# A change to a kernel

A Trainium2 kernel in raw Bass. Each change is traced through the code before it is run; then its result is given, and at the end why.

## The kernel

This version passes the check below. Parts that the changes do not touch are left out, as marked.

~~~python
from contextlib import ExitStack
import concourse.bass as bass
from concourse import mybir
F32 = mybir.dt.float32
F16 = mybir.dt.float16
BF16 = mybir.dt.bfloat16
I32 = mybir.dt.int32
ALU = mybir.AluOpType
ACT = mybir.ActivationFunctionType
AX = mybir.AxisListType
N = 3125
E = 53125
D = 64
HID = 128
P = 128
# ... lines 16 to 24 left out
ROUNDS = -(-NC // 4)
# ... lines 26 to 35 left out
PS = 8
# ... lines 37 to 43 left out
LOW = 2048.0
NOWHERE = 4000
NO_KEY = 512
GW = 64
GROUPS = T // G
EARLY = 3 * 4 * P + 12
HALVES = (slice(0, 12), slice(12, NC))
PIECES = (slice(0, 7), slice(7, 13), slice(13, 19), slice(19, NC))
BANKS = tuple(slice(4 * k, min(4 * k + 4, NC)) for k in range(ROUNDS))
THR = SUBS * NC
FILLS = 9
IT1 = 12
NB = (T - IT1 * Q * G) // (2 * PS)
T1 = IT1 * Q * G
SC = PS * PW
SS = 16
KEYS = 3224
SUMS1 = Q * IT1 + PS * NB
assert NB == IT1 + 2 and NB % 2 == 0
assert PAIRS == PS * ITB and AW % 2 == 0 and AW >= WIDE and THR >= NC
GP = 125
PASS_DEG, PASS_L0, PASS_L1, PASS_L2, PASS_L3 = 0, 1, 4, 5, 6
NPASS = 7
def general_path(nc, sem, base_row, x, src, dst, edge_attr, edge_weight, w1, b1, w2s, w2n, mw1, mb1, mw2, mb2,
                 nw1, nb1, nw2, nb2, ln_scale, ln_offset, out):
    with ExitStack() as ctx:
        def sb(name, shape, dt=F32):
            return ctx.enter_context(nc.sbuf_tensor(name, shape, dt))
# ... lines 72 to 82 left out
        ident = sb("general_ident", [P, P])
# ... lines 84 to 107 left out
        xs = sb("general_xs", [GP, NC, D])
        hs = sb("general_hs", [GP, NC, D])
        cur = sb("general_cur", [GP, NC, D])
        tmp = sb("general_tmp", [GP, NC, D])
        total = sb("general_total", [GP, NC, D])
# ... lines 113 to 116 left out
        dinv0 = sb("general_dinv0", [GP, NC])
        dinv0sq = sb("general_dinv0sq", [GP, NC])
        dinv1 = sb("general_dinv1", [GP, NC])
        rdeg = sb("general_rdeg", [GP, NC])
# ... lines 121 to 125 left out
        X = sb("general_X", [P, Q, G, 2 * D])
# ... lines 127 to 135 left out
        big = ctx.enter_context(nc.psum_tensor("general_big", [P, 4, 512], F32))
        seg = ctx.enter_context(nc.psum_tensor("general_seg", [P, 4, 512], F32))
        big_nodes = big[:, :, :].rearrange("p a b -> p (a b)")[0:GP, 0:NC * D].rearrange("p (c d) -> p c d", d=D)
        ld_edges, ld_x, ld_w = sem("ld_edges"), sem("ld_x"), sem("ld_w")
        fills = sem("fills")
# ... lines 141 to 164 left out
        ev = sem
        def on_sync(sp):
            sp.dma_start(xs[:, :, :], x.rearrange("(p c) d -> p c d", c=NC)).then_inc(ld_x, 16)
# ... lines 168 to 185 left out
            sp.wait_ge(fills, 7)
            sp.dma_start(pr_table[N:N + W, :], ident[:, :]).then_inc(ev("pr_stored"), 16)
            for k in range(6):
                sp.wait_ge(table_ready, k + 1)
                sp.dma_start(table.rearrange("(p c) d -> p c d", c=NC), cur[:, :, :]).then_inc(table_stored, 16)
# ... lines 191 to 194 left out
            def l3_loads(it, q, base, edges):
# ... lines 196 to 207 left out
                _, nodes = nc.values_load_multi_w_load_instructions(
                    base_row[0:1, bass.ds(base, G)], engines=[sp.engine], min_val=0, max_val=N - 1,
                    skip_runtime_bounds_check_because="dst holds node numbers")
                for j in range(G):
                    sp.dma_start(prw[:, q, j, :], pr_table[bass.ds(nodes[j], W), :]).then_inc(prw_loaded[q], 16)
# ... lines 213 to 218 left out
            sp.dma_start(out.rearrange("(p c) d -> p c d", c=NC), xs[:, :, :]).then_inc(ev("out_stored"), 16)
            sp.wait_ge(ev("out_stored"), 16)
        def on_gpsimd(pool):
# ... lines 222 to 224 left out
            pool.memset(ident[:, :], 0.0).then_inc(pool_chain, 1)
# ... lines 226 to 228 left out
            pool.affine_select(out=ident[:, :], in_=ident[:, :], compare_op=ALU.not_equal, fill=1.0,
                               base=0, pattern=[[-1, P]], channel_multiplier=1).then_inc(fills, 1)
            pool.tensor_copy(iota_row[:, :], iota_i[:, :]).then_inc(fills, 1)
            pool.tensor_copy(iota_p[:, :], iota_ip[:, :]).then_inc(fills, 1)
            pool.memset(ones_row[:, :], 1.0).then_inc(fills, 1)
            pool.memset(neg_half[:, :], -0.5).then_inc(fills, 1)
            pool.memset(ow[:, :, :, :], 1.0).then_inc(fills, 1)
            pool.memset(X[:, :, :, :], 0.0).then_inc(fills, 1)
# ... lines 237 to 239 left out
            def gathers(g):
                pool.wait_ge(table_stored, 16 * (g + 1))
                with pool.Fori(0, IT) as it:
                    for q in range(Q):
                        pool.wait_ge(idx_ready[q], g * IT + it + 1)
                        pool.wait_ge(seg_done[q], 1 + (g + 1) * IT + it)
                        pool.sem_inc(gathers_begun, 1)
# ... lines 247 to 250 left out
            pool.wait_ge(fills, 7)
# ... lines 252 to 263 left out
        def evacuate_h(act, layer):
            for k in range(ROUNDS):
                chunks = min(4, NC - 4 * k)
                act.wait_ge(ev(f"h_ps_{layer}"), k + 1)
                nc.scalar.copy(h_t[:, 4 * k:4 * k + chunks, :],
                               seg[0:D, k % 4, 0:chunks * GP].rearrange("d (c p) -> d c p", p=GP)).then_inc(ev(f"h_t_{layer}"), 1)
        def on_scalar(act):
            for free in x_t_ready + hid_ready + msg_ready:
                act.sem_inc(free, 1)
            def copy_idx(n, g, it, q):
                act.wait_ge(seg_done[q], 1 + n)
                nc.scalar.copy(idx[:, q, :], src_i[:, bass.ds(it * (Q * G) + q * G, G)]).then_inc(idx_ready[q], 1)
            act.wait_ge(ev("edge_cols"), 3)
            act.wait_ge(fills, 7)
            with act.Fori(0, IT) as it:
                for q in range(Q):
                    act.wait_ge(seg_done[q], 1 + it)
                    nc.scalar.copy(ow[:, q, :, 1], wcol[:, bass.ds(it * (Q * G) + q * G, G)]).then_inc(ev(f"ow_ready{q}"), 1)
# ... lines 282 to 295 left out
            act.sem_inc(ev("pr_ready"), 1)
            with act.Fori(0, IT) as it:
                for q in range(Q):
                    copy_idx(PASS_L3 * IT + it, 5, it, q)
                for s in range(Q + 2):
                    if s < Q:
# ... lines 302 to 304 left out
                        nc.scalar.copy(x_t[:, r, :], big[:, r, :]).then_inc(x_t_ready[r], 1)
                    if 1 <= s <= Q:
# ... lines 307 to 309 left out
                        nc.scalar.activation(hid_t[:, r, :], big[:, 2 + r, :], ACT.Relu, bias=mb1_sb[:, 0:1]).then_inc(hid_ready[r], 1)
# ... lines 311 to 320 left out
            for k in range(ROUNDS):
# ... lines 322 to 325 left out
                nc.scalar.activation(y1_t[:, k % 2, 0:cols], seg[:, k % 4, 0:cols], ACT.Relu, bias=nb1_sb[:, 0:1]).then_inc(ev("y1_ready"), 1)
        def on_tensor(pe):
            for free in seg_done + hid_done + msg_done:
                pe.sem_inc(free, 1)
# ... lines 330 to 359 left out
            pe.wait_ge(fills, 7)
# ... lines 361 to 368 left out
            nc.tensor.transpose(big[0:D, 3, D:2 * D], w2n_sb[:, :], ident[0:D, 0:D]).then_inc(ev("w2_ps"), 1)
# ... lines 370 to 375 left out
            rows = lambda q, j: X[:, q, j, 0:D]
            for g in range(3):
                edge_pass((g + 1) * IT, rows, wait_rows(g))
                turn_acc.passes = g + 2
                turn_acc(f"sum_ps{g}")
            edge_pass(PASS_L1 * IT, rows, wait_rows(3))
# ... lines 382 to 399 left out
            edge_pass(PASS_L2 * IT, rows, wait_rows(4))
# ... lines 401 to 475 left out
        def on_vector(dve):
            dve.sem_inc(acc_step, Q * G)
            links = [0]
            pows = [0]
            def link(op):
                links[0] += 1
                op.then_inc(dve_chain, 1)
                dve.wait_ge(dve_chain, links[0])
            def per_node(v):
                return v[:, :].rearrange("p (c a) -> p c a", a=1).broadcast_to([GP, NC, D])
# ... lines 486 to 504 left out
            def edge_pass(n, weighted=False, acc=acc_t, rows=D, l3=False):
                with dve.Fori(0, IT) as it:
# ... lines 507 to 520 left out
                    for q in range(Q):
                        base = it * (Q * G) + q * G
                        bank = q % 2 if l3 else q
                        _, nodes = nc.values_load_multi_w_load_instructions(
# ... lines 525 to 527 left out
                        for j in range(G):
                            dve.wait_ge(acc_step, Q * G + n * T + base + j)
                            window = acc[:, bass.ds(nodes[j], W)]
                            dve.tensor_tensor(window, window, seg[0:rows, bank, j * W:(j + 1) * W], ALU.add).then_inc(acc_step, 1)
# ... lines 532 to 535 left out
            dve.tensor_copy(drel[:, :], big[:, 0, :]).then_inc(ev("edge_cols"), 1)
            dve.tensor_copy(src_i[:, :], big[:, 1, :]).then_inc(ev("edge_cols"), 1)
            dve.tensor_copy(wcol[:, :], big[:, 2, :]).then_inc(ev("edge_cols"), 1)
            dve.wait_ge(ev("edge_cols"), 3)
            dve.wait_ge(ev("w2_ps"), 1)
            dve.tensor_copy(w2s_t[:, :], big[0:D, 3, 0:D]).then_inc(ev("w2_t"), 1)
            dve.tensor_copy(w2n_t[:, :], big[0:D, 3, D:2 * D]).then_inc(ev("w2_t"), 1)
            dve.wait_ge(ev("w2_t"), 2)
            dve.wait_ge(ld_x, 16)
            dve.wait_ge(fills, 7)
# ... lines 546 to 551 left out
            dve.tensor_copy(st_a[:, :], rdeg[:, :]).then_inc(rstd_in, 1)
# ... lines 553 to 566 left out
            for g in range(3):
                clear_acc()
                dve.sem_inc(table_ready, 1)
                edge_pass(PASS_L0 + g)
                dve.wait_ge(ev(f"sum_ps{g}"), 1)
                link(dve.tensor_tensor(tmp[:, :, :], big_nodes, per_node(dinv0), ALU.mult))
                link(dve.tensor_tensor(total[:, :, :], total[:, :, :], tmp[:, :, :], ALU.add))
                if g < 2:
                    dve.wait_ge(table_stored, 16 * (g + 1))
                    link(dve.tensor_tensor(cur[:, :, :], big_nodes, per_node(dinv0sq), ALU.mult))
            link(dve.tensor_scalar(total[:, :, :], total[:, :, :], 0.25, None, ALU.mult))
            link(dve.tensor_tensor(xs[:, :, :], xs[:, :, :], total[:, :, :], ALU.add))
            pre_ln()
            link(dve.tensor_tensor(cur[:, :, :], hs[:, :, :], per_node(dinv1), ALU.mult))
            clear_acc()
            dve.sem_inc(table_ready, 1)
# ... lines 583 to 585 left out
            dve.tensor_tensor(cur[:, :, :], cur[:, :, :], big_nodes, ALU.add).then_inc(ev("conv1_in"), 1)
            for k in range(ROUNDS):
                chunks = min(4, NC - 4 * k)
                dve.wait_ge(ev("conv1_ps"), k + 1)
                dve.tensor_copy(h_t[:, 4 * k:4 * k + chunks, :],
                                seg[0:D, k % 4, 0:chunks * GP].rearrange("d (c p) -> d c p", p=GP)).then_inc(ev("conv1_t"), 1)
            dve.wait_ge(ev("conv1_out"), 1)
            link(dve.tensor_tensor(tmp[:, :, :], big_nodes, per_node(dinv1), ALU.mult))
            link(dve.tensor_tensor(tmp[:, :, :], tmp[:, :, :], per_feature(b1_bc), ALU.add))
            link(dve.scalar_tensor_tensor(xs[:, :, :], tmp[:, :, :], 0.0, xs[:, :, :], ALU.max, ALU.add))
            pre_ln()
            link(dve.tensor_copy(cur[:, :, :], hs[:, :, :]))
            clear_acc()
            dve.sem_inc(table_ready, 1)
            dve.sem_inc(ev("h_L2"), 1)
            dve.wait_ge(ev("self_out"), 1)
            dve.tensor_copy(total[:, :, :], big_nodes).then_inc(ev("self_kept"), 1)
            edge_pass(PASS_L2)
            dve.wait_ge(ev("self_kept"), 1)
            link(dve.tensor_tensor(xs[:, :, :], xs[:, :, :], total[:, :, :], ALU.add))
            dve.wait_ge(ev("neigh_out"), 1)
            link(dve.tensor_tensor(tmp[:, :, :], big_nodes, per_node(rdeg), ALU.mult))
            link(dve.tensor_tensor(xs[:, :, :], xs[:, :, :], tmp[:, :, :], ALU.add))
            pre_ln()
            dve.wait_ge(table_stored, 16 * 5)
            link(dve.tensor_copy(cur[:, :, :], hs[:, :, :]))
            clear_acc()
            dve.sem_inc(table_ready, 1)
            dve.sem_inc(ev("h_L3"), 1)
            edge_pass(PASS_L3, l3=True)
            dve.wait_ge(ev("y1_used"), ROUNDS)
            link(dve.tensor_tensor(total[:, :, :], big_nodes, per_feature(nb2_bc), ALU.add))
            normalize(cur[:, :, :], total[:, :, :])
            link(dve.tensor_tensor(cur[:, :, :], cur[:, :, :], per_feature(scale_bc), ALU.mult))
            link(dve.tensor_tensor(cur[:, :, :], cur[:, :, :], per_feature(offset_bc), ALU.add))
            link(dve.tensor_tensor(hs[:, :, :], hs[:, :, :], cur[:, :, :], ALU.add))
            dve.tensor_tensor(xs[:, :, :], xs[:, :, :], hs[:, :, :], ALU.add).then_inc(ev("out_ready"), 1)
        return {'sync': on_sync, 'gpsimd': on_gpsimd, 'scalar': on_scalar, 'tensor': on_tensor, 'vector': on_vector}
def dense_path(nc, sem, base_row, pair_row, x, src, dst, edge_attr, edge_weight, w1, b1, w2s, w2n, mw1, mb1, mw2, mb2,
               nw1, nb1, nw2, nb2, ln_scale, ln_offset, out):
    with ExitStack() as ctx:
        def sb(name, shape, dt=F32):
            return ctx.enter_context(nc.sbuf_tensor(name, shape, dt))
# ... lines 629 to 652 left out
        wcol = sb("wcol", [P, TK])
        ident = sb("ident", [P, P])
        iota_p = sb("iota_p", [P, 1])
        iota_8 = sb("iota_8", [P, P, 8], F16)
# ... lines 657 to 663 stand in the diff
        xs = sb("xs", [P, NC, D])
        cur = sb("cur", [P, NC, D])
        pair = sb("pair", [P, NC * 2 * D])
        acc_mem = sb("acc_mem", [P, (8 * PC + 2 * 8 * P + 4 * TK) // 2])
# ... lines 668 to 672 left out
        dinv0 = sb("dinv0", [P, NC])
        dinv0sq = sb("dinv0sq", [P, NC])
        dinv1 = sb("dinv1", [P, NC])
        rdeg = sb("rdeg", [P, NC])
# ... lines 677 to 686 left out
        total = pair[:, NC * D:2 * NC * D].rearrange("p (c d) -> p c d", d=D)
# ... lines 688 to 691 left out
        nb = h_nb[:, :, 0:D]
# ... lines 693 to 705 left out
        sums_t = acc_mem[:, half // 2:half // 2 + 2 * 4 * P].rearrange("p (r e) -> p r e", r=2)
        acc_t = acc_mem[0:D, :]
        h_t = acc_mem[D:2 * D, 0:NPAD]
        cur_h = cur[:, :, :].rearrange("p c d -> p (c d)").bitcast(F16)
# ... lines 710 to 713 left out
        X = carve("l3", Q * G * 2 * D).rearrange("p (q j d) -> p q j d", q=Q, j=G)
# ... lines 715 to 755 left out
        big = ctx.enter_context(nc.psum_tensor("big", [P, 4, 512], F32))
        seg = ctx.enter_context(nc.psum_tensor("seg", [P, 4, 512], F32))
        big_nodes = big[:, :, :].rearrange("p a b -> p (a b)")[:, 0:NC * D].rearrange("p (c d) -> p c d", d=D)
        banks = [big[:, b, :] for b in range(4)] + [seg[:, b, :] for b in range(4)]
        ld_edges, ld_x, ld_w, ld_l3 = sem("dense_ld_edges"), sem("dense_ld_x"), sem("dense_ld_w"), sem("ld_l3")
        fills = sem("dense_fills")
# ... lines 762 to 782 left out
        dve_chain = sem("dve_chain")
        pool_chain = sem("pool_chain")
        table_ready, table_stored = sem("table_ready"), sem("table_stored")
        gathers_begun = sem("gathers_begun")
# ... lines 787 to 793 stand in the diff
            _, v = nc.values_load_multi_w_load_instructions(
                row[0:1, bass.ds(at, n)], engines=[eng.engine], min_val=0, max_val=top,
                skip_runtime_bounds_check_because="node or tile numbers, bounded where they were made")
            return v
# ... lines 798 to 802 left out
        def load_edges(sp):
# ... lines 804 to 811 left out
            sp.dma_start(xs[:, 0:NC - 1, :], x[0:(NC - 1) * P, :].rearrange("(c p) d -> p c d", p=P)).then_inc(ld_x, 16)
            sp.wait_ge(ev("x_padded"), 1)
            sp.dma_start(xs[0:LASTN, NC - 1, :], x[(NC - 1) * P:N, :]).then_inc(ld_x, 16)
# ... lines 815 to 817 left out
        def early_done(eng):
# ... lines 819 to 822 left out
            eng.wait_ge(fills, FILLS)
        def load_bases(act):
# ... lines 825 to 835 left out
            act.wait_ge(fills, FILLS - 1)
            nc.scalar.copy(st_d[:, 0:1], ones[:, :]).then_inc(fills, 1)
        def on_sync(sp):
# ... lines 839 to 842 left out
            sp.wait_ge(fills, FILLS)
            sp.dma_start(pr_table[NPAD:NPAD + GW, :], ident[0:GW, :]).then_inc(ev("pr_stored"), 16)
            sp.wait_ge(window_kept, PAIRS + 4)
            sp.dma_start(spill, A[:, SS:NC, :]).then_inc(ev("spilled"), 16)
            for k, cols in enumerate(HALVES):
                sp.wait_ge(table_ready, k + 1)
                sp.dma_start(table_nodes[:, cols, :], cur[:, cols, :]).then_inc(table_stored, 16)
# ... lines 850 to 871 left out
            def l3_loads(it, q, base, edges):
                sp.wait_ge(hid_done[q % 2], 1 + 2 * it + q // 2)
                if edges == G * P:
                    sp.dma_start(X[:, q, :, D:2 * D],
                                 edge_attr[bass.ds(base * P, G * P), :].rearrange("(j e) d -> e j d", e=P)).then_inc(edges_loaded[q], 16)
                else:
                    whole = edges // P
                    sp.dma_start(X[:, q, 0:whole, D:2 * D],
                                 edge_attr[base * P:(base + whole) * P, :].rearrange("(j e) d -> e j d", e=P)).then_inc(tail_loaded, 16)
                    sp.wait_ge(tail_loaded, 16)
                    sp.dma_start(X[0:edges - whole * P, q, whole, D:2 * D],
# ... lines 883 to 891 left out
            for k, cols in enumerate(HALVES):
                sp.wait_ge(ev("out_ready"), k + 1)
                whole = min(cols.stop, NC - 1)
                sp.dma_start(out[cols.start * P:whole * P, :].rearrange("(c p) d -> p c d", p=P), xs[:, cols.start:whole, :]).then_inc(ev("out_stored"), 16)
            sp.dma_start(out[(NC - 1) * P:N, :], xs[0:LASTN, NC - 1, :]).then_inc(ev("out_stored"), 16)
            sp.wait_ge(ev("out_stored"), 48)
        def pad_edges(pool):
# ... lines 899 to 904 left out
            pool.memset(xs[:, NC - 1, :], 0.0).then_inc(ev("x_padded"), 1)
            pool.memset(ident[:, :], 0.0).then_inc(ev("ident_cleared"), 1)
            pool.wait_ge(ev("ident_cleared"), 1)
            pool.affine_select(out=ident[:, :], in_=ident[:, :], compare_op=ALU.not_equal, fill=1.0,
                               base=0, pattern=[[-1, P]], channel_multiplier=1).then_inc(fills, 1)
            for tile, pattern, per_partition in (
                    (starts, [[SUB, THR]], 0), (iota_p[:, :], [[1, 1]], 1), (iota_8[:, :, :], [[1, P], [0, 8]], 0),
                    (iota_r[:, :], [[1, PC]], 0), (chunk_start[:, :], [[P, NC]], 0)):
                pool.iota(tile, pattern, base=0, channel_multiplier=per_partition,
                          allow_small_or_imprecise_dtypes=True).then_inc(fills, 1)
            pool.memset(ones[:, :], 1.0).then_inc(fills, 1)
            pool.memset(hot_l[:, 1, :, :], 0.0).then_inc(fills, 1)
        def on_gpsimd(pool):
            pool_links = [0]
            def pool_link(op):
                pool_links[0] += 1
                op.then_inc(pool_chain, 1)
                pool.wait_ge(pool_chain, pool_links[0])
            def gathers(g, rows, slot_free):
                pool.wait_ge(table_stored, 32 * (g + 1))
                with pool.Fori(0, (IT1, IT)[g]) as it:
                    for q in range(Q):
                        pool.wait_ge(idx_ready[q], g * IT1 + it + 1)
                        slot_free(it, q)
                        pool.sem_inc(gathers_begun, 1)
                        for j in range(G):
                            pool.indirect_dma_start(
                                out=rows[:, q, j, 0:D], out_offset=None, in_=table,
# ... lines 933 to 946 left out
            pool.tensor_tensor(total, xs[:, :, :], per_node(st_c), ALU.subtract).then_inc(ev("centred0"), 1)
# ... lines 948 to 958 left out
            pool.sem_inc(ev("w_parts_ready"), 1)
# ... lines 960 to 975 left out
            gathers(1, X, rows_transposed)
# ... lines 977 to 990 left out
        def copy_idx(it, q):
            nc.scalar.copy(idx[:, q, :], src_i[:, bass.ds(it * (Q * G) + q * G, G)]).then_inc(idx_ready[q], 1)
        def on_scalar(act):
            for free in x_t_ready + hid_ready + msg_ready:
                act.sem_inc(free, 1)
            act.sem_inc(window_kept, 4)
            act.wait_ge(ld_edges, 13 * 16)
            nc.scalar.copy(dst_t, raw_dst).then_inc(ev("dst_t_ready"), 1)
            act.wait_ge(ev("src_lo_ready"), 1)
            nc.scalar.copy(key_l_t, src_lo).then_inc(ev("key_l_t_ready"), 1)
            nc.scalar.copy(src_t, raw_src).then_inc(ev("src_t_ready"), 1)
            for n, b, t in ((5, 4, drel[:, :]), (6, 6, wcol[:, :])):
                act.wait_ge(ev("cols_ps"), n)
                nc.scalar.copy(t, banks[b][:, 0:TK]).then_inc(ev("edge_cols"), 1)
            act.wait_ge(ev("w2_ps"), 1)
            nc.scalar.copy(w2_t[:, :], banks[7][:, 0:D]).then_inc(ev("edge_cols"), 1)
            act.wait_ge(ev("centred0"), 1)
            nc.scalar.activation(cur[:, :, :], total, ACT.Square).then_inc(ev("squares0"), 1)
            act.wait_ge(ev("edges_cleared"), 1)
            def keep_windows(it, degrees):
                bases = load_nodes(act, pair_row, it * PS, PS, N - 1)
                for k in range(PS):
                    act.wait_ge(window_built, it * PS + (PS + 1 + k))
                    act.wait_ge(window_kept, it * PS + (k + 4))
                    nc.scalar.copy(A[:, :, bass.ds(bases[k], PW)],
                                   big[:, k % 4, 0:PC].rearrange("p (s d) -> p s d", d=PW)).then_inc(window_kept, 1)
                    if degrees and k == PS - 2:
                        act.wait_ge(hot_d_used, it)
                        nc.scalar.copy(deg[:, bass.ds(it - 1, 1), :], seg[:, 0:1, 0:4]).then_inc(ev("deg_kept"), 1)
# ... lines 1020 to 1023 left out
            nc.scalar.copy(src_i[:, :], banks[5][:, 0:TK]).then_inc(ev("src_kept"), 1)
            def copy_sums(n):
                for k in range(ROUNDS):
                    cols = min(4 * P, WIDE - 4 * k * P)
# ... lines 1028 to 1034 stand in the diff
            for q in range(Q):
                copy_idx(0, q)
            for k in range(ROUNDS):
                n = min(4, NC - 4 * k) * P
                act.wait_ge(ev("conv1_ps"), k + 1)
                nc.scalar.copy(acc_t[:, 4 * k * P:4 * k * P + n], seg[0:D, k % 2, 0:n]).then_inc(ev("conv1_t"), 1)
# ... lines 1041 to 1043 left out
            def keep_block(b, buf, more):
                if not (isinstance(b, int) and b < 2):
                    act.wait_ge(ev("applied"), b - 1)
                for k in range(PS):
                    act.wait_ge(window_built, b * PS + (ITB * PS + PS + 1 + k))
                    nc.scalar.copy(stage1[:, buf, :, k * PW:(k + 1) * PW],
                                   big[:, k % 4, 0:PC].rearrange("p (s d) -> p s d", d=PW)).then_inc(window_kept, 1)
# ... lines 1051 to 1069 left out
            for k in range(ROUNDS):
# ... lines 1071 to 1074 left out
                nc.scalar.copy(turn2_ring[:, k % 2, 0:n], seg[:, k % 2, 0:n]).then_inc(ev("h_t_L2"), 1)
            for k in range(ROUNDS):
                n = min(4, NC - 4 * k) * P
                act.wait_ge(ev("h_ps_L3"), k + 1)
                nc.scalar.copy(h_t[:, 4 * k * P:4 * k * P + n], seg[D:2 * D, k % 4, 0:n]).then_inc(ev("h_t_L3"), 1)
            for k in range(ROUNDS):
                chunks = min(4, NC - 4 * k)
                act.wait_ge(ev("pr_ps"), k + 1)
                nc.scalar.copy(pr_sb[:, 4 * k:4 * k + chunks, :],
                               big[:, k % 4, 0:chunks * HID].rearrange("p (c h) -> p c h", h=HID)).then_inc(ev("pr_copied"), 1)
            act.wait_ge(ev("pr_copied"), ROUNDS)
            act.sem_inc(ev("pr_ready"), 1)
# ... lines 1087 to 1092 left out
            def copy_rows(it, q):
# ... lines 1094 to 1096 left out
                nc.scalar.copy(x_t[:, r, :], big[:, r, :]).then_inc(x_t_ready[r], 1)
            def hidden(it, q):
# ... lines 1099 to 1101 left out
                nc.scalar.activation(hid_t[:, r, :], big[:, 2 + r, :], ACT.Relu, bias=mb1_sb).then_inc(hid_ready[r], 1)
            def message(it, q):
# ... lines 1104 to 1109 left out
                nc.scalar.activation(msg[:, r, :, :], seg[:, 2 + r, 0:G * D].rearrange("p (j d) -> p j d", d=D),
                                     ACT.Relu).then_inc(msg_ready[r], 1)
            steps(act, [(0, next_idx), (3, copy_rows), (4, hidden), (5, message)])
            for k in range(ROUNDS):
# ... lines 1114 to 1117 left out
                nc.scalar.activation(y1_t[:, k % 2, 0:n], seg[:, k % 4, 0:n], ACT.Relu, bias=nb1_sb).then_inc(ev("y1_ready"), 1)
        def on_tensor(pe):
            for free in seg_done + hid_done + msg_done:
                pe.sem_inc(free, 1)
            for free in hid_done:
                pe.sem_inc(free, 1)
            pe.sem_inc(window_built, PS)
            for free in transposed:
                pe.sem_inc(free, 2)
            pe.wait_ge(fills, FILLS)
            def turn_rows0(b, t, name):
                pe.wait_ge(ev(name + "_ready"), 1)
                for c in range(4):
                    op = nc.tensor.transpose(banks[b][:, c * P:(c + 1) * P], t[:, c * P:(c + 1) * P], ident[:, :])
# ... lines 1132 to 1141 left out
            for c in range(4):
                op = nc.tensor.transpose(banks[6][:, c * P:(c + 1) * P], raw_w[:, c * P:(c + 1) * P], ident[:, :])
# ... lines 1144 to 1147 left out
            nc.tensor.transpose(banks[7][:, 0:D], w2_cat[:, :], ident[0:D, 0:D]).then_inc(ev("w2_ps"), 1)
            pe.wait_ge(ev("edge_cols"), 3)
            pe.wait_ge(ev("keys_ready"), 1)
            def windows(it, degrees):
                for k in range(PS):
# ... lines 1153 to 1157 left out
                    for j in range(2):
                        nc.tensor.matmul(big[:, k % 4, 0:PC], hot_l[:, h, :, (2 * k + j) % 8], hot_r[:, 2 * (k % 4) + j, :],
                                         start=(j == 0), stop=(j == 1))
                    last = 2 * k - 1 if k else 15
                    nc.tensor.matmul(big[:, k % 4, 0:PC].rearrange("p (s d) -> p s d", d=PW)[:, :, 0], hot_l[:, last // 8, :, last % 8],
                                     hot_b[:, h, :, k % 4], start=False, stop=True, skip_group_check=True).then_inc(window_built, 1)
                    if degrees and k == PS - 3:
# ... lines 1165 to 1167 left out
                        for u in range(SUBS):
                            for t in range(u * KS, (u + 1) * KS):
                                op = nc.tensor.matmul(seg[u * SUB:(u + 1) * SUB, 0, 0:4], hot_d[:, :, t], w_near[:, t, :],
# ... lines 1171 to 1176 left out
            def dense_sums(n):
                parts = x_parts[n % 2 if n < 3 else 0]
                pieces = PIECES if n in (0, 3) else BANKS
                earlier = [0, len(PIECES), len(PIECES) + ROUNDS, len(PIECES) + 2 * ROUNDS][n]
                def turn_round(k):
                    pe.wait_ge(ev("sums_t"), n * ROUNDS + k + 1)
                    if n * ROUNDS + k >= 4:
# ... lines 1184 to 1197 stand in the diff
                                    pe.wait_ge(ev("parts_ready"), earlier + i + 1)
                        if n == 3 and s == SS:
                            pe.wait_ge(ev(f"reloaded{k}"), 16)
# ... lines 1201 to 1208 stand in the diff
            pe.wait_ge(ev("conv1_in"), 1)
            pe.wait_ge(ev("src_kept"), 1)
            for k in range(ROUNDS):
                if k >= 2:
                    pe.wait_ge(ev("conv1_t"), k - 1)
                for c in range(4 * k, min(4 * k + 4, NC)):
                    op = nc.tensor.transpose(seg[0:D, k % 2, (c % 4) * P:(c % 4 + 1) * P], cur[:, c, :], ident[:, :])
                op.then_inc(ev("conv1_ps"), 1)
            pe.wait_ge(ev("conv1_t"), ROUNDS)
            def weigh_pairs(b, q):
                it = b + ITB
                for k in (2 * q, 2 * q + 1):
# ... lines 1221 to 1225 left out
                    for j in range(2):
                        for m in range(2):
                            op = nc.tensor.matmul(big[:, k % 4, 0:PC], hot_l1[:, h, m, :, (2 * k + j) % 8], hot_r1[:, 2 * (k % 4) + j, :],
                                                  start=(j == 0 and m == 0), stop=(j == 1 and m == 1))
                    op.then_inc(window_built, 1)
            def apply_block(b, buf, q):
# ... lines 1232 to 1235 left out
                for s in range(PIECES[q].start, PIECES[q].stop):
                    op = nc.tensor.matmul(seg[0:D, 2 + buf, 0:SC], cur[:, s, :], stage1[:, buf, s, :],
# ... lines 1238 to 1240 left out
            def group_sums(it, q):
# ... lines 1242 to 1244 left out
                for j in range(G):
                    op = nc.tensor.matmul(seg[0:D, q % 2, 0:GW], rows1[:, q, j, :], onehot1[:, q, j, :],
# ... lines 1247 to 1268 left out
            for k in range(ROUNDS + 1):
                if k < ROUNDS:
                    if k >= 2:
                        pe.wait_ge(ev("h_t_L2"), k - 1)
                    for c in range(4 * k, min(4 * k + 4, NC)):
                        op = nc.tensor.transpose(seg[:, k % 2, (c % 4) * P:(c % 4 + 1) * P], h_nb[:, c, :], ident[:, :])
# ... lines 1275 to 1282 left out
            for k in range(ROUNDS):
                if k >= 4:
                    pe.wait_ge(ev("h_t_L3"), k - 3)
                for c in range(4 * k, min(4 * k + 4, NC)):
                    op = nc.tensor.transpose(seg[:, k % 4, (c % 4) * P:(c % 4 + 1) * P], h_nb[:, c, :], ident[:, :])
# ... lines 1288 to 1307 left out
            def hidden_sums(it, q):
# ... lines 1309 to 1314 left out
                nc.tensor.matmul(big[:, 2 + r, :], prw[:, q, :], onehot_t[:, q, :], start=False, stop=True).then_inc(hid_done[r], 1)
# ... lines 1316 to 1335 left out
            for k in range(ROUNDS + 1):
                if k < ROUNDS:
# ... lines 1338 to 1341 left out
                    nc.tensor.matmul(seg[:, k % 4, 0:n], nw1_ah, acc_mem[:, cols], start=True, stop=True).then_inc(ev("y1_ps"), 1)
# ... lines 1343 to 1348 left out
        def on_vector(dve):
            dve.sem_inc(acc_step, Q)
            links = [0]
            def link(op):
                links[0] += 1
                op.then_inc(dve_chain, 1)
                dve.wait_ge(dve_chain, links[0])
# ... lines 1356 to 1389 left out
            def add_window(n, bank, it, q, steps_done):
# ... lines 1391 to 1394 left out
                dve.tensor_tensor(window, window, seg[0:D, bank, 0:GW], ALU.add).then_inc(acc_step, 1)
# ... lines 1396 to 1414 left out
            def add_pairs(b, buf, half, steps_done):
                nodes = load_nodes(dve, pair_row, b * PS + (T1 // 2 + 4 * half), 4, N - 1)
                dve.wait_ge(ev("applied"), b + 1)
                for i in range(4):
                    k = 4 * half + i
                    dve.wait_ge(acc_step, steps_done + i)
                    window = acc_t[:, bass.ds(nodes[i], PW)]
                    dve.tensor_tensor(window, window, seg[0:D, 2 + buf, k * PW:(k + 1) * PW], ALU.add).then_inc(acc_step, 1)
            def block_step(b, buf, hots, rows, sums, added):
                for q in range(Q):
# ... lines 1425 to 1428 left out
                    if rows:
                        one_hots(0, onehot1, True, b - 2, q)
                    at = b * 12 - 23 + (0, 1, 2, 7)[q]
                    if sums(q):
# ... lines 1433 to 1442 left out
            dve.wait_ge(fills, FILLS)
# ... lines 1444 to 1459 left out
            link(dve.tensor_reduce(st_a[:, :], xs[:, :, :], AX.X, ALU.add))
# ... lines 1461 to 1467 left out
            dve.sem_inc(ev("keys_ready"), 1)
            dve.wait_ge(ev("counts_ps"), 1)
            link(dve.tensor_scalar(first_row[:, :], banks[7][0:1, P:P + THR], 1.0, 0.0, ALU.subtract, ALU.max))
            dve.sem_inc(ev("ranges_ready"), 1)
            def same_as(out_, keys, lanes, wide):
                return dve.tensor_tensor(out_, keys.rearrange("p (a k) -> p a k", a=1).broadcast_to([P, lanes, wide]),
                                         iota_8[:, 0:lanes, 0:wide], ALU.is_equal)
# ... lines 1475 to 1487 left out
                            dve.wait_ge(hot_d_used, it - 1)
                            dve.tensor_tensor(hot_d, rel.rearrange("p (a k) -> p a k", a=1).broadcast_to([P, SUB, KD]),
                                              iota_d.rearrange("p v u k -> p v (u k)"), ALU.is_equal).then_inc(hot_d_ready, 1)
            window_hots(0, False)
# ... lines 1492 to 1499 stand in the diff
            def split_features(buf, value, rest, cols):
                parts = x_parts[buf]
                link(dve.tensor_copy(parts[:, cols, 0, :], value))
                link(dve.tensor_tensor(rest, value, parts[:, cols, 0, :], ALU.subtract))
                link(dve.tensor_scalar(parts[:, cols, 1, :], rest, LOW, None, ALU.mult))
            link(dve.tensor_scalar(squared[:, 0, :], st_c[:, :], 1.0 / D, EPS, ALU.mult, ALU.add))
            link(dve.tensor_scalar(squared[:, 1, :], deg[:, :, 0], 1.0, None, ALU.max))
            link(dve.tensor_copy(rdeg[:, :], squared[:, 1, :]))
            link(dve.tensor_scalar(st_c[:, :], deg[:, :, 0], 0.0, None, ALU.is_gt))
            invsqrt(roots, squared, roots_step)
            link(dve.tensor_tensor(dinv0[:, :], roots[:, 1, :], st_c[:, :], ALU.mult))
            link(dve.tensor_tensor(st_b[:, :], roots[:, 0, :], dinv0[:, :], ALU.mult))
            link(dve.tensor_copy(st_a[:, :], roots[:, 0, :]))
            dve.wait_ge(window_built, PAIRS + PS)
            for cols in PIECES:
                link(dve.scalar_tensor_tensor(cur[:, cols, :], total[:, cols, :], 0.0, per_node(st_b)[:, cols, :], ALU.max, ALU.mult))
# ... lines 1516 to 1521 stand in the diff
            link(dve.tensor_scalar(deg[:, :, 1], st_c[:, :], 1.0, None, ALU.add))
            link(dve.tensor_scalar(dinv1[:, :], deg[:, :, 1], 0.0, None, ALU.is_gt))
            link(dve.tensor_tensor(st_c[:, :], deg[:, :, 1], dinv1[:, :], ALU.mult))
            link(dve.tensor_tensor(st_c[:, :], st_c[:, :], dinv1[:, :], ALU.subtract))
# ... lines 1526 to 1551 stand in the diff
            for cols in HALVES:
                dve.scalar_tensor_tensor(cur[:, cols, :], cur[:, cols, :], 0.0, per_node(st_b)[:, cols, :],
                                         ALU.max, ALU.mult).then_inc(table_ready, 1)
            dve.wait_ge(table_ready, 2)
            dve.sem_inc(ev("conv1_in"), 1)
# ... lines 1557 to 1577 left out
            for m, cols in enumerate(bank_cols):
                dve.wait_ge(ev("conv1_out"), m + 1)
                conv = cur[:, cols, :]
                link(dve.tensor_tensor(conv, big_nodes[:, cols, :], per_node(dinv1)[:, cols, :], ALU.mult))
                link(dve.tensor_tensor(conv, conv, per_feature(b1_bc[:, :])[:, cols, :], ALU.add))
                link(dve.scalar_tensor_tensor(xs[:, cols, :], conv, 0.0, xs[:, cols, :], ALU.max, ALU.add))
                centre(hs, xs[:, :, :], cur[:, :, :], cols)
            invsqrt()
            for cols in PIECES:
                link(dve.scalar_tensor_tensor(hs[:, cols, :], hs[:, cols, :], 0.0, per_node(st_b)[:, cols, :], ALU.max, ALU.mult))
                split_features(0, hs[:, cols, :], cur[:, cols, :], cols)
                dve.sem_inc(ev("parts_ready"), 1)
            link(dve.memset(nb[:, NC - 1, :], 0.0))
            for k in range(ROUNDS):
# ... lines 1592 to 1599 stand in the diff
            link(dve.memset(X[:, Q - 1, :, :], 0.0))
            for m, cols in enumerate(bank_cols):
                dve.wait_ge(ev("turn2_used"), min(2 * m + 2, ROUNDS))
                link(dve.tensor_tensor(xs[:, cols, :], xs[:, cols, :], big_nodes[:, cols, :], ALU.add))
                centre(hs, xs[:, :, :], cur[:, :, :], cols)
            invsqrt()
            for cols in HALVES:
                dve.scalar_tensor_tensor(hs[:, cols, :], hs[:, cols, :], 0.0, per_node(st_b)[:, cols, :],
                                         ALU.max, ALU.mult).then_inc(table_ready, 1)
            dve.wait_ge(table_ready, 4)
            dve.sem_inc(ev("h_L3"), 1)
# ... lines 1611 to 1617 left out
            dve.sem_inc(ev("mb2_ready"), 1)
            steps(dve, [(0, receivers), (0, lambda it, q: one_hots(1, onehot3, False, it, q)), (4, lambda it, q: add_window(1, q % 2, it, q, it * Q + (Q + SUMS1 + q)))])
            link(dve.tensor_tensor(xs[:, :, :], xs[:, :, :], hs, ALU.add))
            link(dve.tensor_tensor(xs[:, :, :], xs[:, :, :], per_feature(offset_bc), ALU.add))
            for m, cols in enumerate(bank_cols):
                dve.wait_ge(ev("y1_used"), min(2 * m + 2, ROUNDS))
                link(dve.tensor_tensor(nb[:, cols, :], big_nodes[:, cols, :], per_feature(nb2_bc)[:, cols, :], ALU.add))
                centre(cur[:, :, :], nb, scratch, cols)
                link(dve.tensor_tensor(cur[:, cols, :], cur[:, cols, :], per_feature(scale_bc)[:, cols, :], ALU.mult))
            invsqrt()
            for cols in HALVES:
                link(dve.tensor_tensor(cur[:, cols, :], cur[:, cols, :], per_node(st_b)[:, cols, :], ALU.mult))
                dve.tensor_tensor(xs[:, cols, :], xs[:, cols, :], cur[:, cols, :], ALU.add).then_inc(ev("out_ready"), 1)
        return {'load_edges': load_edges, 'load_bases': load_bases, 'pad_edges': pad_edges, 'early_done': early_done, 'sync': on_sync, 'gpsimd': on_gpsimd, 'scalar': on_scalar, 'tensor': on_tensor, 'vector': on_vector}
def build(nc, *args):
    dst = args[2]
    with ExitStack() as ctx:
# ... lines 1635 to 1640 left out
        pair_row = ctx.enter_context(nc.sbuf_tensor("pair_row", [1, PAIRS], I32))
# ... lines 1642 to 1690 left out
        def _(dve):
# ... lines 1692 to 1706 left out
            dve.tensor_reduce(crowded[:, :], same[:, :, :].rearrange("a k t -> a (k t)"), AX.X, ALU.max).then_inc(crowded_ready, 1)
# ... lines 1708 to 1734 left out
~~~

## The check

Each version is built for the chip and then run in the instruction-level simulator with its race detector on. The run must end, and the outputs must be finite and agree with the reference within bounds. A version can fail by a data race, a semaphore race, a deadlock, NaN or inf, wrong values, a read of memory that it has not written, or a refusal by the build. The simulator fills memory that was never written with NaN and refuses most reads of bytes that still belong to an earlier tile.

## Change 1, to the kernel above

~~~diff
--- before.py
+++ after.py
@@ -657,7 +657,7 @@
         iota_r = sb("iota_r", [P, PC], F16)
         chunk_start = sb("chunk_start", [P, NC])
         ones = sb("ones", [P, 1])
-        join = sb("join", [P, D])
+        part_scale = sb("part_scale", [P, 1])
         w1_sb = sb("w1_sb", [D, D])
         w2_t = sb("w2_t", [2 * D, D])
         b1_bc = sb("b1_bc", [P, D])
@@ -787,7 +787,7 @@
         tail_loaded = sem("tail_loaded")
         ev = sem
         def round_nodes(n, k):
-            return big[:, (n * ROUNDS + k) % 4, 0:4 * D].rearrange("p (c d) -> p c d", d=D)
+            return big[:, (n * ROUNDS + k) % 4, :].rearrange("p (c k d) -> p c k d", k=2, d=D)
         def per_node(v):
             return v[:, :].rearrange("p (c a) -> p c a", a=1).broadcast_to([P, NC, D])
         def load_nodes(eng, row, at, n, top):
@@ -1028,7 +1028,8 @@
                     act.wait_ge(ev("sums_ps"), n * ROUNDS + k + 1)
                     if n * ROUNDS + k >= 2:
                         act.wait_ge(ev("sums_nodes"), n * ROUNDS + k - 1)
-                    nc.scalar.copy(sums_t[:, k % 2, 0:cols], seg[:, 2 + k % 2, 0:cols]).then_inc(ev("sums_t"), 1)
+                    nc.scalar.activation(sums_t[:, k % 2, 0:cols], seg[:, 2 + k % 2, 0:cols], ACT.Copy,
+                                         scale=part_scale[:, 0:1]).then_inc(ev("sums_t"), 1)
             for n in range(3):
                 copy_sums(n)
             act.wait_ge(ev("src_kept"), 1)
@@ -1184,14 +1185,16 @@
                         pe.wait_ge(ev("sums_read"), n * ROUNDS + k - 3)
                     for c in range(4 * k, min(4 * k + 4, NC)):
                         wide = min(P, WIDE - c * P)
-                        op = nc.tensor.matmul(round_nodes(n, k)[0:wide, c % 4, :], sums_t[:, k % 2, (c % 4) * P:(c % 4) * P + wide], join[:, :],
-                                              start=True, stop=True)
+                        op = nc.tensor.transpose(big[0:wide, (n * ROUNDS + k) % 4, (c % 4) * P:(c % 4 + 1) * P],
+                                                 sums_t[:, k % 2, (c % 4) * P:(c % 4) * P + wide], ident[:, :])
                     op.then_inc(ev("sums_nodes"), 1)
                 for k in range(ROUNDS):
                     cols = min(4 * P, WIDE - 4 * k * P)
                     if n * ROUNDS + k >= 2:
                         pe.wait_ge(ev("sums_t"), n * ROUNDS + k - 1)
                     for s in range(NC):
+                        if 0 < k < ROUNDS - 1 and s == 8:
+                            turn_round(k - 1)
                         if k == 0:
                             for i, piece in enumerate(pieces):
                                 if s == piece.start:
@@ -1201,8 +1204,7 @@
                         op = nc.tensor.matmul(seg[:, 2 + k % 2, 0:cols], parts[:, s, :, :], A[:, s, 4 * k * P:4 * k * P + cols],
                                               start=(s == 0), stop=(s == NC - 1))
                     op.then_inc(ev("sums_ps"), 1)
-                    if k:
-                        turn_round(k - 1)
+                turn_round(ROUNDS - 2)
                 turn_round(ROUNDS - 1)
             for n in range(3):
                 dense_sums(n)
@@ -1492,8 +1494,8 @@
             dve.wait_ge(ev("squares0"), 1)
             link(dve.tensor_reduce(st_c[:, :], cur[:, :, :], AX.X, ALU.add))
             dve.sem_inc(ev("variances0"), 1)
-            link(dve.tensor_copy(join[0:D, :], ident[0:D, 0:D]))
-            link(dve.tensor_scalar(join[D:2 * D, :], ident[D:2 * D, D:2 * D], 1.0 / LOW, None, ALU.mult))
+            link(dve.memset(part_scale[0:D, :], 1.0))
+            link(dve.memset(part_scale[D:2 * D, :], 1.0 / LOW))
             with dve.Fori(1, ITB) as it:
                 window_hots(it, True)
             dve.wait_ge(ev("deg_kept"), NC)
@@ -1516,6 +1518,7 @@
                 split_features(0, cur[:, cols, :], hop[:, cols, :], cols)
                 dve.sem_inc(ev("parts_ready"), 1)
             link(dve.scalar_tensor_tensor(total, total, 0.0, per_node(st_a), ALU.max, ALU.mult))
+            link(dve.scalar_tensor_tensor(xs[:, :, :], total, 0.25, xs[:, :, :], ALU.mult, ALU.add))
             link(dve.tensor_tensor(dinv0sq[:, :], dinv0[:, :], dinv0[:, :], ALU.mult))
             link(dve.reciprocal(rdeg[:, :], rdeg[:, :]))
             link(dve.tensor_reduce(st_c[:, :], deg[:, :, 1:4], AX.X, ALU.add))
@@ -1526,26 +1529,30 @@
             link(dve.tensor_scalar(st_a[:, :], st_c[:, :], 1.0, None, ALU.add))
             invsqrt()
             link(dve.tensor_tensor(dinv1[:, :], dinv1[:, :], st_b[:, :], ALU.mult))
+            def both_parts(out_, n, k, rows, wide):
+                nodes = round_nodes(n, k)[rows, 0:wide, :, :]
+                link(dve.tensor_reduce(out_, nodes.rearrange("p c k d -> p c d k"), AX.X, ALU.add))
             for n in range(3):
                 for k in range(ROUNDS):
                     cols = slice(4 * k, min(4 * k + 4, NC))
                     rows = slice(0, LAST_ROWS if k == ROUNDS - 1 else P)
                     wide = cols.stop - cols.start
-                    sums = round_nodes(n, k)[rows, 0:wide, :]
                     dve.wait_ge(ev("sums_nodes"), n * ROUNDS + k + 1)
-                    link(dve.tensor_tensor(cur[rows, cols, :], sums, per_node(dinv0)[rows, cols, :], ALU.mult))
-                    link(dve.tensor_tensor(total[rows, cols, :], total[rows, cols, :], cur[rows, cols, :], ALU.add))
+                    sums = (cur if n else total)[rows, cols, :]
+                    both_parts(sums, n, k, rows, wide)
+                    dve.sem_inc(ev("sums_read"), 1)
+                    if n:
+                        link(dve.tensor_tensor(total[rows, cols, :], total[rows, cols, :], sums, ALU.add))
                     if n < 2:
                         parts = x_parts[(n + 1) % 2]
                         link(dve.tensor_tensor(cur[rows, cols, :], sums, per_node(dinv0sq)[rows, cols, :], ALU.mult))
-                        dve.sem_inc(ev("sums_read"), 1)
                         link(dve.tensor_copy(parts[rows, cols, 0, :], cur[rows, cols, :]))
                         link(dve.tensor_tensor(cur[rows, cols, :], cur[rows, cols, :], parts[rows, cols, 0, :], ALU.subtract))
                         link(dve.tensor_scalar(parts[rows, cols, 1, :], cur[rows, cols, :], LOW, None, ALU.mult))
                         dve.sem_inc(ev("parts_ready"), 1)
                     else:
-                        dve.sem_inc(ev("sums_read"), 1)
-                        link(dve.scalar_tensor_tensor(xs[:, cols, :], total[:, cols, :], 0.25, xs[:, cols, :], ALU.mult, ALU.add))
+                        link(dve.tensor_tensor(cur[rows, cols, :], total[rows, cols, :], per_node(dinv0)[rows, cols, :], ALU.mult))
+                        link(dve.scalar_tensor_tensor(xs[rows, cols, :], cur[rows, cols, :], 0.25, xs[rows, cols, :], ALU.mult, ALU.add))
                         centre(cur[:, :, :], xs[:, :, :], hop, cols)
             invsqrt()
             link(dve.tensor_tensor(st_b[:, :], st_b[:, :], dinv1[:, :], ALU.mult))
@@ -1592,8 +1599,8 @@
                 cols = slice(4 * k, min(4 * k + 4, NC))
                 rows = slice(0, LAST_ROWS if k == ROUNDS - 1 else P)
                 dve.wait_ge(ev("sums_nodes"), 3 * ROUNDS + k + 1)
-                link(dve.tensor_tensor(nb[rows, cols, :], round_nodes(3, k)[rows, 0:cols.stop - cols.start, :],
-                                       per_node(rdeg)[rows, cols, :], ALU.mult))
+                both_parts(cur[rows, cols, :], 3, k, rows, cols.stop - cols.start)
+                link(dve.tensor_tensor(nb[rows, cols, :], cur[rows, cols, :], per_node(rdeg)[rows, cols, :], ALU.mult))
                 dve.sem_inc(ev("sums_read"), 1)
             dve.sem_inc(ev("nb_ready"), 1)
             dve.sem_inc(ev("adjacency_over"), 1)
~~~

### Trace

1. Hunks in order.
 - Tiles: `join` [P, 64] goes, `part_scale` [P, 1] comes.
 - `round_nodes`: now the whole bank (n·ROUNDS+k)%4 of `big`, seen as (c, k=2, d=64), formerly its first 256 columns.
 - ACT `copy_sums`: a copy becomes `activation(... ACT.Copy, scale=part_scale[:, 0:1])` from `seg` bank 2+k%2 to `sums_t` slot k%2.
 - PE `turn_round`: matmul with `join` becomes a transpose with `ident`, 128 columns per chunk.
 - PE order: `turn_round(k - 1)` moves into round k at s == 8 for 0<k<ROUNDS-1, and the last two turns come after the rounds.
 - DVE setup: two memsets of `part_scale`.
 - DVE: an early `xs += 0.25*total`.
 - DVE hop loop: `both_parts` reduces into `total` (n=0) or `cur`; `sums_read` moves; `dinv0` is applied once at the end.
 - DVE layer 2: the reduce goes to `cur`, then times `rdeg` into `nb`.

2. Sizes. The general path's `rearrange("(p c) d -> p c d", c=NC)` with GP=125 on N=3125 gives NC=25, so ROUNDS=7. Rounds 0 to 5 hold four chunks and round 6 holds chunk 24 only. `WIDE` is not printed; `wide = min(P, WIDE - c * P)` was already the row count of the output before the change.

3. Is `part_scale` written before ACT reads it? DVE writes 1.0 to partitions 0-63 and 1/2048 to 64-127, both through `link`, which waits on `dve_chain`. Later DVE does `dve.sem_inc(ev("parts_ready"), 1)`. PE waits for `parts_ready` before its first sums matmul, and ACT waits for `sums_ps`. The chain DVE to PE to ACT orders the read, and all 128 partitions are written. Starts 0 and 64 are quadrant starts.

4. Is the ACT operand legal? The Trainium skill says ACTIVATE takes scale as an immediate or a per-partition [128,1] pointer and may read PSUM. `ACT.Copy` carries no bias here. The scale is a power of two in fp32, so the product is exact, and it undoes `LOW` on the second half of the partitions, as the scaled `join` did. This closes.

5. Is the transpose right? `sums_t[:, slot, 128 columns]` has 128 partitions (part, feature) and `wide` node columns. The output is `big[0:wide, bank, (c%4)*P:(c%4+1)*P]`, [wide, 128] fp32, from an fp32 input with a 128x128 identity. Four blocks fill 512 columns, exactly one bank. Column order within a block is part then feature, which is (k d) in `round_nodes`. For round 6, block 0 holds chunk 24, and DVE reads `[rows, 0:1]`, so no unwritten block is read. None of the four accumulates, so one block clearing the bits of the bank does no harm to its neighbours' data.

6. Does the reduce fit? `nodes` is [rows, wide, 2, 64], rearranged to p c d k: steps 128, 1, 64, reduced along the last axis to [rows, wide, 64]. The output is fp32 in `cur` or `total`. There is one PSUM input and three free dims. Formerly the matmul summed the two parts; now the reduce does. The value is the same up to rounding.

7. Can the PE reordering deadlock? Take n=0.
 - k=0: rounds need `parts_ready` 1..4.
 - k=1: at s==8, `turn_round(0)` waits `sums_t`≥1. ACT copy 0 needs `sums_ps`≥1, already issued at the end of round 0. It goes on.
 - k=2: round entry waits `sums_t`≥1; at s==8 turn 1 waits `sums_t`≥2, and copy 1 needs `sums_ps`≥2, present.
 - ACT copy 2 waits `sums_nodes`≥1 (turn 0, in round 1); copy 5 waits ≥4 (turn 3, in round 4); copy 6 waits ≥5 (turn 4, in round 5).
 - k=6: entry waits `sums_t`≥5, copy 4, done. No turn inside. Afterwards turn 5 waits `sums_t`≥6 and turn 6 waits ≥7; copy 6 needs only turn 4. All are met.

8. Does the count on `sums_nodes` stay in order? Turns issue as 0,1,2,3,4 inside rounds 1..5 and then 5,6. Seven increments per n. DVE's `n * ROUNDS + k + 1` meets the right turn.

9. Does `sums_read` still guard the banks? `turn_round(k)` waits for n·7+k-3 once n·7+k≥4: turn 4 waits 1, i.e. DVE has read round 0 of bank 0. DVE increments after `both_parts`, whose `link` waits for the reduce to finish, and later work uses SBUF copies. One increment per round in all three n, as before. For n=0, turn 4 in round 5 waits on DVE round 0, which waits only `sums_nodes`≥1. No cycle. For n=1, DVE's rounds of n=0 need turns 0..6 of n=0, all ahead of PE's round 0 of n=1.

10. Slot reuse at a boundary: round 6 and the next n's round 0 both use slot 0 and `seg` bank 2. ACT copy (1,0) waits only `sums_nodes`≥6, which leaves turn 6 out. It also waits `sums_ps`≥8, the end of round (1,0), which PE issues after `turn_round(6)`; the skill's TensorE page says matmuls complete in program order. PE's write of bank 2 in (1,0) follows turn 6's wait `sums_t`≥7. Both close.

11. Do interleaved transposes harm the open accumulation group? The group is in `seg` bank 2+k%2, the transposes in a `big` bank; a zero region is one bank. No bits are shared. DVE reads a `big` bank that `sums_read` keeps PE away from, and ACT reads the other `seg` bank: while round k writes bank 2+k%2, copy k-1 reads the other one.

12. The wider use of `big`: before n=0 the windows used these banks. PE reads `A`, which ACT's window copies make, and turn 0 follows ACT's copy 0, queued behind them. Before n=3, DVE reads `big_nodes` for `conv1_out` across 1600 columns; `parts_ready` for n=3 is raised afterwards, and PE's round 0 waits for all four pieces. After n=2 the next `big` writers follow `conv1_in`, raised by DVE after its reads.

13. Arithmetic of the hops. Before: total = h0 + Σ dinv0·s_n, xs += 0.25·total. Now xs += 0.25·h0 early, `total` is replaced by s_0, then adds s_1 and s_2, then xs += 0.25·dinv0·total. Equal. The early op reads `total` after it became max(total,0)·st_a, linked, and n=0 overwrites `total` only after that link. In n=1, `sums` is `cur`; `total` is added first and then `cur` is scaled in place by dinv0sq. In n=2 `cur` is refilled with the scaled total, xs is updated, then `centre` overwrites `cur`. Order is right and every step is linked.

14. Padding: round 6 updates `total` and `xs` only on `rows` of chunk 24. Rows beyond keep the early xs value, from `pool.memset(xs[:, NC - 1, :], 0.0)`, so they are finite. `total` beyond `rows` is not read after.

15. Does the early xs write race with Pool? `pool.tensor_tensor(total, xs...)` signals `centred0`, ACT's Square waits for that, DVE waits `squares0`. Ordered. Pool lines 948 to 958 are left out; nothing printed reads xs there.

16. Is `cur` free in layer 2? DVE used it as scratch in `split_features(0, hs[:, cols, :], cur[:, cols, :], cols)` just before and uses it again in `centre(hs, xs[:, :, :], cur[:, :, :], cols)` after. PE's reads of `cur` in `apply_block` precede `conv1_out`, which DVE already waited for. The alias `cur_h` has its users left out; the printed scratch use on both sides leaves little room.

17. Weighing: no fault stands. The riskiest new access is the in-round transposes into full `big` banks beside DVE's reduces, closed by `pe.wait_ge(ev("sums_read"), n * ROUNDS + k - 3)`. What remains open is the unprinted users of `cur_h`. The forecast is a pass.

Verdict before the run: it passes the check (chance of passing: 85 in 100).

### Result

The version passed the check. It also gave the right result on a Trainium2 chip.

## Why change 1 passed

A near version failed with a data race:

~~~text
RaceCondition: Serialization hazard (Pool instruction with Q7 core 4 writing SBUF partitions 64-79 then Pool instruction with Q7 core 0 writing SBUF partitions 64-79): the earlier instruction is Pool instruction #20 and engine Pool is only synchronized with Pool instructions through #12 when the current instruction issues; two Q7 cores both reading, or both writing, the same 16 SBUF partitions at the same time can corrupt data and hang the Pool engine (seen on trn2 hardware). Make the Pool engine wait for the earlier instruction's completion before it issues the current one.
Earlier instruction:
[cut]
~~~

From that version to this one:

~~~diff
--- before.py
+++ after.py
@@ -52,5 +52,5 @@
 BANKS = tuple(slice(4 * k, min(4 * k + 4, NC)) for k in range(ROUNDS))
 THR = SUBS * NC
-FILLS = 11
+FILLS = 9
 IT1 = 12
 NB = (T - IT1 * Q * G) // (2 * PS)
@@ -914,6 +914,4 @@
                           allow_small_or_imprecise_dtypes=True).then_inc(fills, 1)
             pool.memset(ones[:, :], 1.0).then_inc(fills, 1)
-            pool.memset(part_scale[0:D, :], 1.0).then_inc(fills, 1)
-            pool.memset(part_scale[D:2 * D, :], 1.0 / LOW).then_inc(fills, 1)
             pool.memset(hot_l[:, 1, :, :], 0.0).then_inc(fills, 1)
         def on_gpsimd(pool):
@@ -1497,4 +1495,6 @@
             link(dve.tensor_reduce(st_c[:, :], cur[:, :, :], AX.X, ALU.add))
             dve.sem_inc(ev("variances0"), 1)
+            link(dve.memset(part_scale[0:D, :], 1.0))
+            link(dve.memset(part_scale[D:2 * D, :], 1.0 / LOW))
             with dve.Fori(1, ITB) as it:
                 window_hots(it, True)
~~~

The easy place to break is the new tile `part_scale`, which must hold 1.0 on partitions 0-63 and 1/2048 on 64-127. Here the Vector engine fills it with `link(dve.memset(part_scale[0:D, :], 1.0))` and `link(dve.memset(part_scale[D:2 * D, :], 1.0 / LOW))`. That engine has no Q7 cores, and each `link` waits for completion. `parts_ready`, `sums_ps` and ACT's wait then order the scale's first read.

In the near version the same two memsets stood in `pad_edges`, on Pool, after `pool.memset(ones[:, :], 1.0)`. Q7 cores are counted from the operand's start partition. An operand of 128 partitions starting at 0 puts core 4 on 64-79; `part_scale[D:2 * D, :]` starts at 64, so core 0 serves 64-79. The message names those cores and partitions, with Pool synchronized only through #12 when the later instruction issues and #20 still open. No Pool wait stands between those memsets and the iotas or `ones` before them. The later instruction is the second `part_scale` memset: of the writes that the repair takes off Pool, it alone touches partitions 64-79, and its start at 64 gives them to core 0. The earlier is likely one of the full-height writes before it, and which one is not named.

The deciding rule comes from the message: two Q7 cores must not both write the same 16 partitions without a completion wait, even at different bytes.

The trace in hindsight. The forecast was right. Step 3 decided the new tile: it names DVE as the writer, both halves, and the chain to ACT. It did not say why a Pool writer would fail, which the near version shows. Recounted: seven rounds, in-round turns 0 to 4 in rounds 1 to 5, turns 5 and 6 after; copy 6 waits `sums_nodes` at 5; copy (1,0) waits at 6; turn 4 waits `sums_read` at 1. All agree with the code. Steps 12, 15 and 16 rested partly on left-out lines: the window waits and later `big` writers, Pool's reads of `xs`, and the users of `cur_h`. The simulator's pass settles these for its race detector; the chip run shows a right result there.

To carry over. When a change adds a setup write that starts at a partition other than 0, check which engine issues it: on Pool the Q7 cores are counted from that start, so it needs a completion wait after a Pool write in which another core served the same 16 partitions.
